# A change to a kernel

A Trainium2 kernel in raw Bass. Each change is traced through the code before it is run; then its result is given, and at the end why.

## The inputs

The reference program's inputs, by name, type and shape:

~~~text
L0_attn_x: float32 [2, 2048, 256]
L0_attn_norm_w: float32 [256]
L0_attn_in_proj_w: float32 [1024, 256]
L0_attn_conv_w: float32 [512, 4]
L0_attn_conv_b: float32 [512]
L0_attn_x_proj_w: float32 [48, 512]
L0_attn_dt_proj_w: float32 [512, 16]
L0_attn_dt_proj_b: float32 [512]
L0_attn_A_log: float32 [512, 16]
L0_attn_D: float32 [512]
L0_attn_out_proj_w: float32 [256, 512]
L0_ffn_w1_w: float32 [1024, 256]
L0_ffn_w1_s: float32 [1024]
L0_ffn_w2_w: float32 [1024, 256]
L0_ffn_w2_s: float32 [1024]
L0_ffn_h1_w: float32 [1024, 1024]
L0_ffn_h1_s: float32 [1024]
L0_ffn_h2_w: float32 [1024, 1024]
L0_ffn_h2_s: float32 [1024]
L0_ffn_w3_w: float32 [256, 1024]
L0_ffn_w3_s: float32 [256]
~~~

## The kernel

This version passes the check below. Parts that the changes do not touch are left out, as marked.

~~~python
from contextlib import ExitStack
import concourse.bass as bass
from concourse import mybir
ALU = mybir.AluOpType
ACT = mybir.ActivationFunctionType
AX = mybir.AxisListType
F32 = mybir.dt.float32
F32R = mybir.dt.float32r
I32 = mybir.dt.int32
P = 128
T = 256
TT = T // P
# ... lines 13 to 15 left out
class Steps:
    def __init__(self, sem, names):
        self.sem, self.names = sem, list(names)
        self.per_chunk = len(self.names)
    def at(self, chunk, name):
        return chunk * self.per_chunk + (2 * self.per_chunk + self.names.index(name) + 1)
    def piece(self, chunk, index):
        return chunk * (16 * self.per_chunk) + index * 16 + (2 * self.per_chunk + 1) * 16
def build(nc, x, in_proj, x_proj, dt_proj, out_proj, w1, w2, h1, h2, w3, cols, w3_s, out):
    B, L, DM = x.shape
    R, DI = dt_proj.shape
    N = (x_proj.shape[1] - R) // 2
    HID = w1.shape[1]
    CONV = 4
    DT, KM, HM = DI // P, DM // P, HID // P
# ... lines 31 to 33 left out
    at, col_at = 0, {}
# ... lines 35 to 42 left out
    with ctx:
        def sb(name, shape, dt=F32):
            return ctx.enter_context(nc.sbuf_tensor(name, shape, dt))
        def pb(name, shape):
            return ctx.enter_context(nc.psum_tensor(name, shape, F32))
# ... lines 48 to 56 stand in the diff
        w_h1 = sb("w_h1", [P, HM, HID], F32R)
        w_h2 = sb("w_h2", [P, HM, HID], F32R)
        w_3 = sb("w_3", [P, HM, DM], F32R)
        s_3 = sb("s_3", [P, DM])
        col = sb("col", [P, COLS])
# ... lines 62 to 85 stand in the diff
        xt = sb("xt", [P, TT, DM])
        o = sb("o", [P, TT, DM])
        x1_both = sb("x1", [P, 2, TT, DM])
# ... lines 89 to 103 left out
        STAGES = [(w, src, k) for w, src, n in ((w_1, w1, KM), (w_2, w2, KM), (w_h1, h1, HM), (w_h2, h2, HM))
                  for k in range(n)] + [(w_3, w3, k) for k in range(0, HM, SC // DM)]
        inexact = sb("inexact", [1, 1])
        some_inexact = sb("some_inexact", [1, 1], I32)
# ... lines 108 to 115 stand in the diff
            return col[:, col_at[name] + i:col_at[name] + i + n]
# ... lines 117 to 127 stand in the diff
                        ["hi1_1", "lo1_1", "hi2_1", "lo2_1", "out", "stats", "aggr", "w", "n1", "n2", "r",
# ... lines 129 to 146 stand in the diff
        tail_pool = Steps(sem("tail_pool"), ["lo0_0"])
# ... lines 148 to 153 stand in the diff
        end_piece_in = Steps(sem("end_piece_in"), range(END_PIECES))
        end_piece_used = Steps(sem("end_piece_used"), range(END_PIECES))
        cols_in = sem("cols_in")
        small_in = sem("small_in")
# ... lines 158 to 160 left out
        stage_marked = sem("stage_marked")
# ... lines 162 to 168 stand in the diff
        staging = [Rw[:, i * HM // 2:(i + 1) * HM // 2, :].rearrange("p a b -> p (a b)") for i in range(2)]
        staging.append(x1_both[:, :, :, :].rearrange("p i t d -> p (i t d)"))
        counts = fP[0][0:1, :, :].rearrange("p a b -> p (a b)")
        def start(eng, *steps):
            for s in steps:
                eng.sem_inc(s.sem, 2 * s.per_chunk)
# ... lines 175 to 187 left out
        HALVES = 2 * N
# ... lines 189 to 193 left out
        def slot(par, n):
            return (n + par) % 3
# ... lines 196 to 210 stand in the diff
                    return tail_vec, c - 1, "xf_lo"
                if name == "w3":
                    return end_vec, c - 2, "out"
                if name.startswith("h2"):
                    return end_act, c - 2, name
                if name.startswith("h1"):
                    return tail_act, c - 1, name
                return (tail_act if name[0] == "a" else tail_vec), c - 1, f"{name[0]}{2 * int(name[1:]) + 1}"
            assert len(USES) % 2 == 1
            at = USES.index(use) - 2
            while at >= 0:
                of_end = USES[at] == "w3" or USES[at].startswith("h2")
                if end if of_end else tail:
                    return reader(c, USES[at])
                at -= 2
            return reader(c - 1, USES[at + len(USES)])
        block = ctx.enter_context(nc.Block())
        @block.sync
        def _(sp):
            start(sp, xh_in, xt_in, out_stored, tail_piece_in, end_piece_in)
            sp.sem_inc(tail_piece_in.sem, 30 * TAIL_PIECES)
            sp.sem_inc(end_piece_in.sem, 30 * END_PIECES)
            sp.dma_start(xh[:, :, :], x_in[0]).then_inc(xh_in.sem, 16)
# ... lines 234 to 242 stand in the diff
            def load_stage(s):
                w, src, k = STAGES[s]
# ... lines 245 to 304 left out
            sp.wait_ge(out_stored.sem, out_stored.at(CHUNKS - 1, "landed"))
# ... lines 306 to 324 stand in the diff
                    pool.wait_ge(head_vec.sem, head_vec.at(h, "res"))
                    pool.wait_ge(head_act.sem, head_act.at(h, "l"))
                    pool.tensor_tensor(X[hp][:, :, :], X[hp][:, :, :], e_sp[:, :, :],
                                       ALU.add).then_inc(head_pool.sem, 1)
                if hs == 29:
                    pool.wait_ge(head_vec.sem, head_vec.at(h, "delta"))
# ... lines 331 to 339 left out
            def end_step(g, gp, hs):
                if hs == 0:
                    low_half(tail_act, g, "hi1_0").then_inc(end_pool.sem, 1)
                if hs == 12:
                    low_half(end_act, g, "hi2_0").then_inc(end_pool.sem, 1)
            def body(c, par, scan=False, head=False, tail=False, end=False, prepare=False,
# ... lines 346 to 368 stand in the diff
                    mm = pe.matmul(dst, lhs(i), rhs(i), start=(i == 0), stop=(i == k - 1))
                return mm
            def split_products(dst, w, cols_, hi, lo, k, used, landed, chunk, piece):
                for i in range(k):
                    if piece is None:
                        pe.matmul(dst, w[:, i, cols_], hi[:, i, :], start=(i == 0), stop=False)
                        mm = pe.matmul(dst, w[:, i, cols_], lo[:, i, :], start=False, stop=(i == k - 1))
                    else:
# ... lines 377 to 380 left out
                        mm = pe.matmul(dst, part, lo[:, i, :].bitcast(F32), start=False, stop=(i == k - 1))
                        if i % 2 == 1:
                            mm.then_inc(used.sem, 1)
                if piece is not None:
# ... lines 385 to 413 stand in the diff
                                              ident[:, :])
                    mm.then_inc(head_pe.sem, 1)
                if 10 <= hs < 14:
                    q = hs - 10
                    if q == 0:
                        pe.wait_ge(head_act.sem, head_act.at(h, "hT"))
                        pe.wait_ge(head_act.sem, head_act.at(h - 1, "v1"))
                    else:
                        pe.wait_ge(head_act.sem, head_act.at(h, ("hT", "u0", "u1")[q - 1]))
                    for d in range(2):
                        m = 2 * q + d
                        mm = products(hP[(q + 1) % 2][:, d, :], lambda k: w_in[:, k, m * P:(m + 1) * P],
                                      lambda k: hT[:, k, :], KM)
                    mm.then_inc(head_pe.sem, 1)
                if hs == 20:
                    pe.wait_ge(head_act.sem, head_act.at(h, "z0"))
                    products(hP[1][0:XC, 0, :], lambda k: w_x[:, k, :], lambda k: uc[hp][:, k, :],
                             DT).then_inc(head_pe.sem, 1)
# ... lines 432 to 443 stand in the diff
                    pe.wait_ge(tail_vec.sem, tail_vec.at(f, "xf_lo"))
                steps, chunk, reader = last_reader(f + 1, name)
                pe.wait_ge(steps.sem, steps.at(chunk, reader))
                for t in range(2):
                    m = 2 * i + t
                    mm = split_products(ring(1 - fp, name)[:, t, :], (w_1, w_2)[which], slice(m * P, (m + 1) * P),
# ... lines 450 to 469 left out
            def last_product(g, gp, stream, tail):
# ... lines 471 to 474 left out
                for t in range(TT):
                    dst = ring(gp, "w3")[:, t, :]
                    tok = slice(t * P, (t + 1) * P)
                    for k in range(HM):
                        if not stream:
                            pe.matmul(dst, Ghi[:, k, tok], w_3[:, k, :], start=(k == 0), stop=False)
                            mm = pe.matmul(dst, Glo[:, k, tok], w_3[:, k, :], start=False, stop=(k == HM - 1))
# ... lines 482 to 486 left out
                if stream:
                    pe.wait_ge(end_piece_used.sem, end_piece_used.at(g, END_PIECES - 1))
                    mm = pe.nop()
# ... lines 490 to 495 stand in the diff
                    for t in range(TT):
# ... lines 497 to 503 stand in the diff
                    for k in range(KM):
                        for t in range(TT):
                            mm = pe.transpose(ring(1 - fp, "xfT")[:, k, t * P:(t + 1) * P],
# ... lines 507 to 520 left out
            def end_step(g, gp, hs, tail):
# ... lines 522 to 526 left out
                if hs == 14:
                    with pe.If(some_lo[0] != 0):
                        last_product(g, gp, True, tail)
                    with pe.Else():
                        last_product(g, gp, False, tail)
            def body(c, par, scan=False, head=False, tail=False, end=False, prepare=False,
# ... lines 533 to 547 stand in the diff
                        tail_step(c - 1, 1 - par, hs)
                    if head:
# ... lines 550 to 552 left out
                    for s in stages_at(c, hs - 1):
                        pe.wait_ge(stage_marked, s + 1)
                        for i in range(2):
                            mm = pe.matmul(counts, ones[:, :], staging[s % 3][:, i * 2 * T:(i + 1) * 2 * T],
# ... lines 557 to 560 left out
                        some_lo[0] = pe.value_load(some_inexact[0:1, 0:1], min_val=0, max_val=1)
# ... lines 562 to 568 stand in the diff
            act.wait_ge(A_made, 1)
            act.mul(A[:, :], A[:, :], -1.0).then_inc(A_made, 1)
            act.wait_ge(A_made, 2)
            def round_stage(s):
                w, src, k = STAGES[s]
# ... lines 574 to 602 stand in the diff
                                       scale=sm[:, r, t:t + 1], bias=sm[:, r + 1, t:t + 1])
                return a
            def head_step(h, hp, hs):
                if hs in (3, 5):
                    i, src, w = (1, 0, "w") if hs == 3 else (2, 6, "w2")
# ... lines 608 to 617 left out
                    act.wait_ge(head_pe.sem, head_pe.at(h, "hT"))
# ... lines 619 to 627 left out
                if hs == 13:
                    act.wait_ge(head_act.sem, head_act.at(h, "u1"))
                    act.wait_ge(tail_pe.sem, tail_pe.at(h - 2, "out"))
                    for d in range(DT):
                        a = act.activation(uc[hp][:, d, :], u_ext[:, d, CONV - 1:], ACT.Identity,
                                           scale=c_("conv_w", d * CONV + CONV - 1), bias=c_("conv_b", d))
# ... lines 634 to 644 stand in the diff
                        a = act.activation(delta[hp][:, d, :], hP[q][:, i, :], ACT.Relu, bias=c_("dt_b", d))
                    a.then_inc(head_act.sem, 1)
# ... lines 647 to 653 stand in the diff
                if head:
                    act.wait_ge(head_vec.sem, head_vec.at(h, "tap2"))
                    act.activation(uc[hp][:, :, :], uc[hp][:, :, :], ACT.Silu).then_inc(head_act.sem, 1)
                    act.wait_ge(head_pe.sem, head_pe.at(h, "z0"))
                    act.activation(z[hp][:, 0:2, :], hP[1][:, :, :], ACT.Silu).then_inc(head_act.sem, 1)
                if tail:
                    act.wait_ge(tail_act.sem, tail_act.at(f, f"a{HM - 1}"))
                    for i in range(2):
                        half = slice(i * HM // 2, (i + 1) * HM // 2)
                        act.activation(Rw[:, half, :], Rw[:, half, :], ACT.Silu).then_inc(tail_act.sem, 1)
                if head:
                    act.wait_ge(head_pe.sem, head_pe.at(h, "z1"))
# ... lines 666 to 685 stand in the diff
                    if hs == 15:
                        act.wait_ge(end_pool.sem, end_pool.at(f - 1, "lo2_0"))
                        act.wait_ge(end_vec.sem, end_vec.at(f - 1, "lo2_1"))
# ... lines 689 to 696 left out
                    act.wait_ge(end_pe.sem, end_pe.at(f - 1, "w3"))
# ... lines 698 to 717 left out
            def end_step(g, gp, hs):
# ... lines 719 to 733 left out
                if hs == 18:
                    act.wait_ge(end_vec.sem, end_vec.at(g, "nmr"))
                    normed(o, o, fsm, 3).then_inc(end_act.sem, 1)
            def body(c, par, scan=False, head=False, tail=False, end=False, prepare=False,
# ... lines 738 to 749 stand in the diff
                        tail_step(c - 1, 1 - par, hs)
                    if head:
                        head_step(c + 1, 1 - par, hs)
                    if hs == 19:
                        silus(c + 1, 1 - par, c - 1, 1 - par, head, tail)
                    for s in stages_at(c, hs):
                        round_stage(s)
# ... lines 757 to 768 stand in the diff
                n = SC // src.shape[1]
# ... lines 770 to 780 left out
            def stats(steps, c, names, src, stat, mv, w):
# ... lines 782 to 788 left out
                a.then_inc(steps.sem, 1)
                dve.wait_ge(steps.sem, steps.at(c, names[1]))
# ... lines 791 to 811 stand in the diff
                    stats(head_vec, h, ("x_stats", "x_aggr"), xh, hstat, hmv, hsm[:, 0, :])
                if hs == 4:
                    r1 = mr[hp][:, 0, :]
# ... lines 815 to 840 left out
                if hs in (14, 15, 16):
# ... lines 842 to 844 left out
                    else:
                        dve.wait_ge(head_vec.sem, head_vec.at(h, f"tap{k - 1}"))
                    for d in range(DT):
# ... lines 848 to 860 stand in the diff
                                      ALU.add, ALU.add).then_inc(head_vec.sem, 1)
                    dve.wait_ge(head_vec.sem, head_vec.at(h, "t1"))
                    dve.tensor_tensor(X[hp][:, :, :], e_sp[:, :, :], X[hp][:, :, :],
# ... lines 864 to 875 left out
            def split_input(f, fp):
                dve.wait_ge(tail_act.sem, tail_act.at(f, "xf_hi"))
                dve.wait_ge(end_pe.sem, end_pe.at(f - 1, "w3"))
# ... lines 879 to 894 stand in the diff
                        a = dve.scalar_tensor_tensor(o[:, t, :], xt[:, t, :], mr[fp][:, 0, t:t + 1],
                                                     ring(1 - fp, "out")[:, t, :], ALU.mult, ALU.add)
                    a.then_inc(tail_vec.sem, 1)
                    dve.wait_ge(tail_vec.sem, tail_vec.at(f, "o_mul"))
                    for t in range(TT):
                        a = dve.tensor_scalar(o[:, t, :], o[:, t, :], mr[fp][:, 1, t:t + 1], None, ALU.add)
# ... lines 901 to 917 stand in the diff
                if 16 <= hs < 20:
                    i = hs - 16
                    if 2 * i == HM // 2 and head:
                        dve.wait_ge(head_pe.sem, head_pe.at(f + 2, "z1"))
# ... lines 922 to 932 left out
                    dve.wait_ge(end_pe.sem, end_pe.at(f - 1, "w3"))
                    split_high(tail_vec, f, "gated1", tail_vec, "hi0_1")
            def end_step(g, gp, hs):
# ... lines 936 to 940 left out
                    dve.wait_ge(end_pe.sem, end_pe.at(g, "w3"))
                    dve.tensor_tensor(o[:, :, :], ring(gp, "w3")[:, :, :],
                                      s_3[:, None, :].broadcast_to([P, TT, DM]), ALU.mult).then_inc(end_vec.sem, 1)
# ... lines 944 to 949 left out
                if hs == 19:
                    dve.wait_ge(end_act.sem, end_act.at(g, "norm"))
                    dve.tensor_tensor(x1[gp][:, :, :], x1[gp][:, :, :], o[:, :, :], ALU.add).then_inc(end_vec.sem, 1)
            def body(c, par, scan=False, head=False, tail=False, end=False, prepare=False,
# ... lines 954 to 966 stand in the diff
                        end_step(c - 2, par, hs)
                    if tail:
# ... lines 969 to 982 left out
def kernel(**inputs):
# ... lines 984 to 989 left out
    A, F = "L0_attn_", "L0_ffn_"
# ... lines 991 to 1011 left out
~~~

## The check

Each version is built for the chip and then run in the instruction-level simulator with its race detector on. The run must end, and the outputs must be finite and agree with the reference within bounds. A version can fail by a data race, a semaphore race, a deadlock, NaN or inf, wrong values, a read of memory that it has not written, or a refusal by the build. The simulator fills memory that was never written with NaN and refuses most reads of bytes that still belong to an earlier tile.

## Change 1, to the kernel above

~~~diff
--- before.py
+++ after.py
@@ -48,9 +48,10 @@
         def sem(name):
             return ctx.enter_context(nc.semaphore(name))
         w_in = sb("w_in", [P, KM, 2 * DI])
-        XC = 4 * N + R
+        AT_DT, AT_C = 2 * 32, 3 * 32
+        XC = AT_C + N
         w_x = sb("w_x", [P, DT, XC])
-        w_dt = sb("w_dt", [XC, DI])[4 * N:XC, :]
+        w_dt = sb("w_dt", [AT_DT + R, DI])[AT_DT:AT_DT + R, :]
         w_out = sb("w_out", [P, DT, DM])
         w_1 = sb("w_1", [P, KM, HID], F32R)
         w_2 = sb("w_2", [P, KM, HID], F32R)
@@ -62,24 +63,25 @@
         A = sb("A", [P, DT * N])
         ident = sb("ident", [P, P])
         ones = sb("ones", [P, 1])
-        pick = sb("pick", [4 * N, 2 * N], F32R)
         xh = sb("xh", [P, TT, DM])
         u_ext = sb("u_ext", [P, DT, CONV - 1 + T])
         uc = [sb(f"uc{i}", [P, DT, T]) for i in range(2)]
         z = [sb(f"z{i}", [P, DT, T]) for i in range(2)]
         delta = [sb(f"delta{i}", [P, DT, T]) for i in range(2)]
         X = [sb(f"X{i}", [P, DT, T]) for i in range(2)]
-        BC = [sb(f"BC{i}", [4 * N, T], F32R) for i in range(2)]
+        xdbl = sb("xdbl", [XC, T])
+        CT = [sb(f"CT{i}", [P, TT, N]) for i in range(2)]
         e_sp = sb("e_sp", [P, DT, T])
         hn = e_sp[:, 0:2, :]
         hT = e_sp[:, 2:4, :]
-        dtx = e_sp[4 * N:XC, 3, :]
+        dtx = xdbl[AT_DT:AT_DT + R, :]
         hstat = sb("hstat", [P, TT, 6])
         hmv = sb("hmv", [P, TT, 2])
         hsm = sb("hsm", [P, 14, TT])
-        dA = [sb(f"dA{i}", [P, DT, T]) for i in range(2)]
-        Bs = sb("Bs", [P, T])
-        Cs = sb("Cs", [P, T])
+        LOADS, PER_LOAD = 8, N // 8
+        Bs = sb("Bs", [P, 2, PER_LOAD, T])
+        b_rows = nc.dram_tensor("b_rows", [2, N * T], F32, kind="Internal")
+        acc = sb("acc", [P, TT, DI])
         S = [sb(f"S{i}", [P, DT, T]) for i in range(3)]
         gate = sb("gate", [P, 1])
         carry = sb("carry", [P, N, DT])
@@ -108,8 +110,8 @@
         LAYER_PIECES = HM * HM // 2
         TAIL_PIECES = 2 * HM + LAYER_PIECES
         END_PIECES = LAYER_PIECES + TT * HM
-        yP = pb("yP", [P, DT, T])
-        bP = [pb(f"bP{i}", [P, 2, T]) for i in range(2)]
+        dA = [pb(f"dA{i}", [P, 2, T]) for i in range(2)]
+        sT = [pb(f"sT{i}", [P, DI]) for i in range(TT)]
         hP = [pb(f"hP{i}", [P, 2, T]) for i in range(2)]
         fP = [pb(f"fP{i}", [P, 2, T]) for i in range(2)]
         def c_(name, i, n=1):
@@ -117,11 +119,12 @@
         head_vec = Steps(sem("head_vec"),
                          ["x_stats", "x_aggr", "w", "n1", "n2", "r1", "q1", "q2", "w2", "nmr1",
                           "m1", "m2", "r2", "r12", "nmr12", "halo", "tap0", "tap1", "tap2",
-                          "bc_hi", "bc_lo", "t1", "res", "delta"])
+                          "t1", "res", "delta"])
         scan_vec = Steps(sem("scan_vec"),
-                         [f"{k}{n}" for n in range(N) for k in ("s0_", "s1_", "s2_", "s3_", "carry", "g")])
+                         [f"{k}{n}" for n in range(N) for k in ("d01_", "d23_")])
+        acc_vec = Steps(sem("acc_vec"), [f"y{t}_{n}" for n in range(N) for t in range(TT)])
         tail_vec = Steps(sem("tail_vec"),
-                         ["y_d", "yz", "o_mul", "o_add", "o_stats", "o_aggr", "o_w", "o_n1", "o_n2",
+                         ["y_d0", "y_d1", "yz", "o_mul", "o_add", "o_stats", "o_aggr", "o_w", "o_n1", "o_n2",
                           "o_r", "o_nmr", "x1", "x_stats", "x_aggr", "x_w", "x_n1", "x_n2", "x_r",
                           "x_nmr", "xf_lo"] + [f"b{m}" for m in range(HM)] + ["gated0", "gated1", "hi0_1", "lo0_1"])
         end_vec = Steps(sem("end_vec"),
@@ -129,18 +132,17 @@
                          "nmr", "sum"])
         head_act = Steps(sem("head_act"),
                          ["ln1", "ex1", "ln2", "ex2", "hn", "hT", "u0", "u1", "cbase", "silu", "z0", "z1",
-                          "dtx", "v0", "v1", "e", "l"])
-        scan_act = Steps(sem("scan_act"),
-                         [f"{k}{n}" for n in range(N) for k in ("b", "e0_", "e1_", "e2_", "e3_", "c")])
+                          "dtx", "v0", "v1", "e", "ct", "l"])
+        decay_act = Steps(sem("decay_act"), [f"{k}{n}" for n in range(N) for k in ("e01_", "e23_")])
+        carry_act = Steps(sem("carry_act"), [f"h{n}" for n in range(N)])
         tail_act = Steps(sem("tail_act"),
                          ["o_ln", "o_ex", "o_norm", "x_ln", "x_ex", "xf", "xf_hi"] + [f"a{m}" for m in range(HM)]
                          + ["silu0", "silu1", "hi0_0"] + [f"h1_{m}" for m in range(HM)] + ["gelu1_0", "hi1_0", "gelu1_1"])
         end_act = Steps(sem("end_act"), [f"h2_{m}" for m in range(HM)] + ["gelu2_0", "hi2_0", "gelu2_1", "ln", "ex", "norm"])
-        head_pe = Steps(sem("head_pe"), ["hT", "u0", "u1", "z0", "z1", "xp", "d0", "d1"])
-        bcast_pe = Steps(sem("bcast_pe"), [f"b{n}" for n in range(N)])
-        sum_pe = Steps(sem("sum_pe"), [f"y{n}" for n in range(N)])
+        head_pe = Steps(sem("head_pe"), ["hT", "u0", "u1", "z0", "z1", "xp", "d0", "d1", "cT"])
+        turn_pe = Steps(sem("turn_pe"), [f"t{t}_{n}" for n in range(N) for t in range(TT)])
         tail_pe = Steps(sem("tail_pe"),
-                        ["out", "xfT"] + [f"{branch}{i}" for i in range(HM // 2) for branch in "ab"] + [f"h1_{m}" for m in range(HM)])
+                        ["yT0", "yT1", "out", "xfT"] + [f"{branch}{i}" for i in range(HM // 2) for branch in "ab"] + [f"h1_{m}" for m in range(HM)])
         end_pe = Steps(sem("end_pe"), [f"h2_{m}" for m in range(HM)] + ["w3"])
         head_pool = Steps(sem("head_pool"), ["log1p", "X"])
         scan_pool = Steps(sem("scan_pool"), [f"dBu{n}" for n in range(N)])
@@ -148,6 +150,8 @@
         end_pool = Steps(sem("end_pool"), ["lo1_0", "lo2_0"])
         xh_in = Steps(sem("xh_in"), ["dma"] * 15 + ["landed"])
         xt_in = Steps(sem("xt_in"), ["dma"] * 15 + ["landed"])
+        b_stored = Steps(sem("b_stored"), ["dma"] * 15 + ["landed"])
+        b_in = [Steps(sem(f"b_in{i}"), range(LOADS // 2)) for i in range(2)]
         out_stored = Steps(sem("out_stored"), ["dma"] * 15 + ["landed"])
         tail_piece_in = Steps(sem("tail_piece_in"), range(TAIL_PIECES))
         tail_piece_used = Steps(sem("tail_piece_used"), range(TAIL_PIECES))
@@ -162,7 +166,7 @@
         stage_counted = sem("stage_counted")
         flag_set = sem("flag_set")
         ident_made = sem("ident_made")
-        pick_made = sem("pick_made")
+        gaps_clear = sem("gaps_clear")
         A_made = sem("A_made")
         carry_clear = sem("carry_clear")
         SMALL, LATE = 5, 2
@@ -196,15 +200,17 @@
         def slot_before(c, par, n):
             for m in range(n - 1, -1, -1):
                 if slot(par, m) == slot(par, n):
-                    return c, f"y{m}"
+                    return c, m
             for m in range(N - 1, -1, -1):
                 if slot(1 - par, m) == slot(par, n):
-                    return c - 1, f"y{m}"
-        USES = (["out"] + [f"h2_{m}" for m in range(HM)] + ["xfT", "w3"] + [f"{branch}{i}" for i in range(HM // 2) for branch in "ab"] + [f"h1_{m}" for m in range(HM)])
+                    return c - 1, m
+        USES = (["yT0", "yT1", "h2_0", "h2_1", "out"] + [f"h2_{m}" for m in range(2, HM)] + ["xfT", "w3"] + [f"{branch}{i}" for i in range(HM // 2) for branch in "ab"] + [f"h1_{m}" for m in range(HM)])
         def ring(par, use):
             return fP[(par + USES.index(use)) % 2]
         def last_reader(c, use, tail=True, end=True):
             def reader(c, name):
+                if name[:2] == "yT":
+                    return tail_vec, c - 1, f"y_d{name[2]}"
                 if name == "out":
                     return tail_vec, c - 1, "o_mul"
                 if name == "xfT":
@@ -234,9 +240,10 @@
             sp.dma_start(col[:, :], cols).then_inc(cols_in, 16)
             sp.dma_start(w_in[:, :, :], in_proj.rearrange("(k p) n -> p k n", p=P)).then_inc(small_in, 16)
             xp = x_proj.rearrange("(k p) n -> p k n", p=P)
-            sp.dma_start(w_x[:, :, 4 * N:XC], xp[:, :, 0:R]).then_inc(small_in, 16)
-            sp.dma_start(w_x[:, :, 0:2 * N], xp[:, :, R:R + 2 * N]).then_inc(small_in, 16)
-            sp.dma_start(w_x[:, :, 2 * N:4 * N], xp[:, :, R:R + 2 * N]).then_inc(small_in, 16)
+            sp.wait_ge(gaps_clear, 1)
+            sp.dma_start(w_x[:, :, AT_DT:AT_DT + R], xp[:, :, 0:R]).then_inc(small_in, 16)
+            sp.dma_start(w_x[:, :, 0:N], xp[:, :, R:R + N]).then_inc(small_in, 16)
+            sp.dma_start(w_x[:, :, AT_C:XC], xp[:, :, R + N:R + 2 * N]).then_inc(small_in, 16)
             sp.dma_start(w_dt, dt_proj).then_inc(small_in, 16)
             sp.dma_start(w_out[:, :, :], out_proj.rearrange("(k p) n -> p k n", p=P)).then_inc(late_in, 16)
             sp.dma_start(s_3[:, :], w3_s.partition_broadcast(P)).then_inc(late_in, 16)
@@ -306,19 +313,24 @@
         @block.gpsimd
         def _(pool):
             start(pool, head_pool, scan_pool, tail_pool, end_pool)
+            pool.memset(w_x[:, :, :], 0.0).then_inc(gaps_clear, 1)
             pool.memset(ones[:, :], 1.0).then_inc(ident_made, 1)
             pool.memset(ident[:, :], 0.0).then_inc(ident_made, 1)
             pool.wait_ge(ident_made, 2)
             pool.affine_select(out=ident[:, :], in_=ident[:, :], compare_op=ALU.not_equal, fill=1.0,
                                base=0, pattern=[[-1, P]], channel_multiplier=1).then_inc(ident_made, 1)
             def front(c, par, n):
-                pool.wait_ge(scan_act.sem, scan_act.at(c, f"b{n}"))
+                if n % PER_LOAD == 0:
+                    q = n // PER_LOAD
+                    pool.wait_ge(b_in[q % 2].sem, b_in[q % 2].piece(c, q // 2))
                 if n == 0:
                     pool.wait_ge(head_pool.sem, head_pool.at(c, "X"))
-                before, read = slot_before(c, par, n)
-                pool.wait_ge(sum_pe.sem, sum_pe.at(before, read))
+                before, m = slot_before(c, par, n)
+                pool.wait_ge(turn_pe.sem, turn_pe.at(before, f"t{TT - 1}_{m}"))
+                pool.wait_ge(carry_act.sem, carry_act.at(before, f"h{m}"))
+                row = Bs[:, n // PER_LOAD % 2, n % PER_LOAD, :]
                 pool.tensor_tensor(S[slot(par, n)][:, :, :], X[par][:, :, :],
-                                   Bs[:, None, :].broadcast_to([P, DT, T]),
+                                   row[:, None, :].broadcast_to([P, DT, T]),
                                    ALU.mult).then_inc(scan_pool.sem, 1)
             def head_step(h, hp, hs):
                 if hs == 27:
@@ -346,23 +358,22 @@
                      seq_start=None, head_seq_start=None, j=None):
                 for hs in range(HALVES):
                     n = hs // 2
-                    if scan and hs % 2 == 0 and n + 1 < N:
-                        front(c, par, n + 1)
-                    if head and hs == HALVES - 2:
-                        front(c + 1, 1 - par, 0)
+                    if scan and hs % 2 == 1 and n + 2 < N:
+                        front(c, par, n + 2)
                     if end:
                         end_step(c - 2, par, hs)
                     if tail:
                         tail_step(c - 1, 1 - par, hs)
                     if head:
                         head_step(c + 1, 1 - par, hs)
+                    if head and hs >= HALVES - 2:
+                        front(c + 1, 1 - par, hs - (HALVES - 2))
             iterate(pool, body)
         @block.tensor
         def _(pe):
-            start(pe, head_pe, bcast_pe, sum_pe, tail_pe, end_pe, tail_piece_used, end_piece_used)
+            start(pe, head_pe, turn_pe, tail_pe, end_pe, tail_piece_used, end_piece_used)
             pe.wait_ge(ident_made, 3)
             pe.wait_ge(small_in, 16 * SMALL)
-            pe.wait_ge(pick_made, 1)
             some_lo = [None]
             def products(dst, lhs, rhs, k):
                 for i in range(k):
@@ -385,29 +396,21 @@
                     pe.wait_ge(used.sem, used.at(chunk, piece + k // 2 - 1))
                     mm = pe.nop()
                 return mm
-            def bcast(c, par, n):
-                if n == 0:
-                    pe.wait_ge(head_vec.sem, head_vec.at(c, "bc_lo"))
-                if n >= 2:
-                    pe.wait_ge(scan_act.sem, scan_act.at(c, f"c{n - 2}"))
+            def turn(c, par, n, t):
+                if t == 0:
+                    pe.wait_ge(scan_vec.sem, scan_vec.at(c, f"d23_{n}"))
+                if n > 0:
+                    pe.wait_ge(acc_vec.sem, acc_vec.at(c, f"y{t}_{n - 1}"))
                 else:
-                    pe.wait_ge(scan_act.sem, scan_act.at(c - 1, f"c{N - 2 + n}"))
-                for i, r in ((0, n), (1, N + n)):
-                    mm = pe.matmul(bP[n % 2][:, i, :], pick[:, r:r + 1].broadcast_to([4 * N, P]), BC[par][:, :],
-                                   start=True, stop=True)
-                mm.then_inc(bcast_pe.sem, 1)
-            def state_sum(c, par, n):
-                pe.wait_ge(scan_vec.sem, scan_vec.at(c, f"g{n}"))
-                if n == 0:
-                    pe.wait_ge(tail_vec.sem, tail_vec.at(c - 1, "y_d"))
-                for i in range(DT // 2):
-                    mm = pe.matmul(yP[:, 2 * i:2 * i + 2, :], ident[:, :], S[slot(par, n)][:, 2 * i:2 * i + 2, :],
-                                   start=(n == 0), stop=(n == N - 1))
-                mm.then_inc(sum_pe.sem, 1)
+                    pe.wait_ge(acc_vec.sem, acc_vec.at(c - 1, f"y{t}_{N - 1}"))
+                for d in range(DT):
+                    mm = pe.transpose(sT[t][:, d * P:(d + 1) * P], S[slot(par, n)][:, d, t * P:(t + 1) * P],
+                                      ident[:, :])
+                mm.then_inc(turn_pe.sem, 1)
             def head_step(h, hp, hs):
                 if hs == 8:
                     pe.wait_ge(head_act.sem, head_act.at(h, "hn"))
-                    pe.wait_ge(head_act.sem, head_act.at(h - 1, "v0"))
+                    pe.wait_ge(head_act.sem, head_act.at(h - 1, "ct"))
                     for k in range(KM):
                         for t in range(TT):
                             mm = pe.transpose(hP[0][:, k, t * P:(t + 1) * P], hn[:, t, k * P:(k + 1) * P],
@@ -432,12 +435,15 @@
                 if hs == 22:
                     pe.wait_ge(head_act.sem, head_act.at(h, "dtx"))
                     for q in range(2):
-                        if q == 1:
-                            pe.wait_ge(head_vec.sem, head_vec.at(h, "bc_lo"))
                         for d in range(2):
                             m = 2 * q + d
                             mm = pe.matmul(hP[q][:, d, :], w_dt[:, m * P:(m + 1) * P], dtx, start=True, stop=True)
                         mm.then_inc(head_pe.sem, 1)
+                if hs == 25:
+                    pe.wait_ge(head_act.sem, head_act.at(h, "v0"))
+                    for t in range(TT):
+                        mm = pe.transpose(hP[0][:, t, 0:XC], xdbl[:, t * P:(t + 1) * P], ident[0:XC, 0:XC])
+                    mm.then_inc(head_pe.sem, 1)
             def branch(f, fp, which, i, stream):
                 name = f"{'ab'[which]}{i}"
                 if name == "a0":
@@ -490,6 +496,16 @@
                 mm.then_inc(end_pe.sem, 1)
             def tail_step(f, fp, hs):
                 if hs == 2:
+                    for i in range(2):
+                        steps, chunk, name = last_reader(f + 1, f"yT{i}")
+                        pe.wait_ge(steps.sem, steps.at(chunk, name))
+                        for t in range(TT):
+                            pe.wait_ge(acc_vec.sem, acc_vec.at(f, f"y{t}_{N - 1}"))
+                            for d in range(2):
+                                mm = pe.transpose(ring(1 - fp, f"yT{i}")[:, d, t * P:(t + 1) * P],
+                                                  acc[:, t, (2 * i + d) * P:(2 * i + d + 1) * P], ident[:, :])
+                        mm.then_inc(tail_pe.sem, 1)
+                if hs == 4:
                     pe.wait_ge(tail_vec.sem, tail_vec.at(f, "yz"))
                     steps, chunk, name = last_reader(f + 1, "out")
                     pe.wait_ge(steps.sem, steps.at(chunk, name))
@@ -497,7 +513,7 @@
                         mm = products(ring(1 - fp, "out")[:, t, :], lambda k: z[fp][:, k, t * P:(t + 1) * P],
                                       lambda k: w_out[:, k, :], DT)
                     mm.then_inc(tail_pe.sem, 1)
-                if hs == 11:
+                if hs == 13:
                     pe.wait_ge(tail_act.sem, tail_act.at(f, "xf"))
                     steps, chunk, name = last_reader(f + 1, "xfT")
                     pe.wait_ge(steps.sem, steps.at(chunk, name))
@@ -533,15 +549,10 @@
                      seq_start=None, head_seq_start=None, j=None):
                 for hs in range(HALVES):
                     n = hs // 2
-                    if hs % 2 == 1:
-                        if scan and n + 2 < N:
-                            bcast(c, par, n + 2)
-                        if head and n + 2 >= N:
-                            bcast(c + 1, 1 - par, n + 2 - N)
-                        if scan and n > 0:
-                            state_sum(c, par, n - 1)
-                    if tail and hs == 0:
-                        state_sum(c - 1, 1 - par, N - 1)
+                    if scan and n > 0:
+                        turn(c, par, n - 1, hs % 2)
+                    if tail and n == 0:
+                        turn(c - 1, 1 - par, N - 1, hs % 2)
                     if end:
                         end_step(c - 2, par, hs, tail)
                     if tail:
@@ -562,7 +573,9 @@
             iterate(pe, body)
         @block.scalar
         def _(act):
-            start(act, head_act, scan_act, tail_act, end_act)
+            start(act, head_act, decay_act, carry_act, tail_act, end_act, b_stored, b_in[0], b_in[1])
+            for landed in b_in:
+                act.sem_inc(landed.sem, 30 * (LOADS // 2))
             act.wait_ge(cols_in, 16)
             act.preload_act_table_set(LN_EXP)
             act.activation(A[:, :], c_("A_log", 0, DT * N), ACT.Exp).then_inc(A_made, 1)
@@ -574,29 +587,38 @@
                 n = SC // src.shape[1]
                 act.wait_ge(stage_in[s % 3], 16 * (s // 3 + 1))
                 act.copy(w[:, k:k + n, :], staging[s % 3].rearrange("p (k n) -> p k n", k=n)).then_inc(stage_hi, 1)
-            def front(c, par, n, first):
-                if first:
-                    act.wait_ge(bcast_pe.sem, bcast_pe.at(c, f"b{n}"))
-                    if n >= 1:
-                        act.wait_ge(scan_pool.sem, scan_pool.at(c, f"dBu{n - 1}"))
-                    else:
-                        act.wait_ge(scan_pool.sem, scan_pool.at(c - 1, f"dBu{N - 1}"))
-                    act.copy(Bs[:, :], bP[n % 2][:, 0, :]).then_inc(scan_act.sem, 1)
-                    if n == 0:
-                        act.wait_ge(head_vec.sem, head_vec.at(c, "delta"))
-                for d in ((0, 1) if first else (2, 3)):
-                    if n >= 2:
-                        act.wait_ge(scan_vec.sem, scan_vec.at(c, f"s{d}_{n - 2}"))
-                    else:
-                        act.wait_ge(scan_vec.sem, scan_vec.at(c - 1, f"s{d}_{N - 2 + n}"))
-                    act.activation(dA[n % 2][:, d, :], delta[par][:, d, :], ACT.Exp,
-                                   scale=A[:, d * N + n:d * N + n + 1]).then_inc(scan_act.sem, 1)
-            def copy_C(c, n):
+            def front(c, par, n, half):
+                if half == 0 and n == 0:
+                    act.wait_ge(head_vec.sem, head_vec.at(c, "delta"))
+                read = ("d01_", "d23_")[half]
                 if n >= 1:
-                    act.wait_ge(scan_vec.sem, scan_vec.at(c, f"g{n - 1}"))
+                    act.wait_ge(scan_vec.sem, scan_vec.at(c, f"{read}{n - 1}"))
                 else:
-                    act.wait_ge(scan_vec.sem, scan_vec.at(c - 1, f"g{N - 1}"))
-                act.copy(Cs[:, :], bP[n % 2][:, 1, :]).then_inc(scan_act.sem, 1)
+                    act.wait_ge(scan_vec.sem, scan_vec.at(c - 1, f"{read}{N - 1}"))
+                for i in range(2):
+                    d = 2 * half + i
+                    a = act.activation(dA[half][:, i, :], delta[par][:, d, :], ACT.Exp,
+                                       scale=A[:, d * N + n:d * N + n + 1])
+                a.then_inc(decay_act.sem, 1)
+            def keep(c, par, n):
+                act.wait_ge(scan_vec.sem, scan_vec.at(c, f"d23_{n}"))
+                act.copy(carry[:, n, :], S[slot(par, n)][:, :, T - 1]).then_inc(carry_act.sem, 1)
+            def store_B(h, hp):
+                act.wait_ge(head_act.sem, head_act.at(h, "dtx"))
+                for landed in b_in:
+                    act.wait_ge(landed.sem, landed.piece(h - 2, LOADS // 2 - 1))
+                act.dma_start(b_rows[hp, :].rearrange("(n t) -> n t", n=N), xdbl[0:N, :]).then_inc(b_stored.sem, 16)
+            def load_B(h, hp, q):
+                if q == 0:
+                    act.wait_ge(b_stored.sem, b_stored.at(h, "landed"))
+                last = (q + 1) * PER_LOAD - 1 - 2 * PER_LOAD
+                if last >= 0:
+                    act.wait_ge(scan_pool.sem, scan_pool.at(h, f"dBu{last}"))
+                else:
+                    act.wait_ge(scan_pool.sem, scan_pool.at(h - 1, f"dBu{N + last}"))
+                row = b_rows[hp, q * PER_LOAD * T:(q + 1) * PER_LOAD * T]
+                act.dma_start(Bs[:, q % 2, :, :].rearrange("p n t -> p (n t)"),
+                              row.partition_broadcast(P)).then_inc(b_in[q % 2].sem, 16)
             def normed(dst, src, sm, r):
                 for t in range(TT):
                     a = act.activation(dst[:, t, :], src[:, t, :], ACT.Identity,
@@ -634,11 +656,16 @@
                     a.then_inc(head_act.sem, 1)
                 if hs == 21:
                     act.wait_ge(head_pe.sem, head_pe.at(h, "xp"))
-                    act.wait_ge(tail_vec.sem, tail_vec.at(h - 2, "gated1"))
-                    act.copy(dtx, hP[1][4 * N:XC, 0, :]).then_inc(head_act.sem, 1)
+                    act.wait_ge(head_pe.sem, head_pe.at(h - 1, "cT"))
+                    act.wait_ge(b_stored.sem, b_stored.at(h - 1, "landed"))
+                    act.copy(xdbl[:, :], hP[1][0:XC, 0, :]).then_inc(head_act.sem, 1)
+                if hs == 22:
+                    store_B(h, hp)
                 if hs in (23, 24):
                     q = hs - 23
-                    act.wait_ge(head_pe.sem, head_pe.at(h, "d1"))
+                    if q == 0:
+                        act.wait_ge(tail_vec.sem, tail_vec.at(h - 2, "gated1"))
+                    act.wait_ge(head_pe.sem, head_pe.at(h, f"d{q}"))
                     for i in range(2):
                         d = 2 * q + i
                         act.activation(e_sp[:, d, :], hP[q][:, i, :], ACT.Abs, bias=c_("dt_b", d))
@@ -647,7 +674,12 @@
                 if hs == 24:
                     act.wait_ge(head_act.sem, head_act.at(h, "v1"))
                     act.activation(e_sp[:, :, :], e_sp[:, :, :], ACT.Exp, scale=-1.0).then_inc(head_act.sem, 1)
+                if hs in (24, 28):
+                    load_B(h, hp, (hs - 24) // 4)
                 if hs == 26:
+                    act.wait_ge(head_pe.sem, head_pe.at(h, "cT"))
+                    act.wait_ge(acc_vec.sem, acc_vec.at(h - 2, f"y{TT - 1}_{N - 1}"))
+                    act.copy(CT[hp][:, :, :], hP[0][:, :, AT_C:XC]).then_inc(head_act.sem, 1)
                     act.wait_ge(head_vec.sem, head_vec.at(h, "res"))
                     act.activation(e_sp[:, :, :], e_sp[:, :, :], ACT.Ln, bias=1.0).then_inc(head_act.sem, 1)
             def silus(h, hp, f, fp, head, tail):
@@ -666,20 +698,20 @@
                     act.activation(z[hp][:, 2:4, :], hP[0][:, :, :], ACT.Silu).then_inc(head_act.sem, 1)
                 act.preload_act_table_set(LN_EXP)
             def tail_step(f, fp, hs):
-                if hs in (5, 8):
-                    s, src = ("o", 0) if hs == 5 else ("x", 5)
+                if hs in (7, 10):
+                    s, src = ("o", 0) if hs == 7 else ("x", 5)
                     act.wait_ge(tail_vec.sem, tail_vec.at(f, f"{s}_w"))
                     act.activation(tsm[:, src + 1, :], tsm[:, src, :], ACT.Ln).then_inc(tail_act.sem, 1)
                     act.wait_ge(tail_act.sem, tail_act.at(f, f"{s}_ln"))
                     act.activation(tsm[:, src + 2, :], tsm[:, src + 1, :], ACT.Exp,
                                    scale=-0.5).then_inc(tail_act.sem, 1)
-                if hs == 6:
+                if hs == 8:
                     act.wait_ge(tail_vec.sem, tail_vec.at(f, "o_nmr"))
                     normed(o, o, tsm, 3).then_inc(tail_act.sem, 1)
-                if hs == 10:
+                if hs == 12:
                     act.wait_ge(tail_vec.sem, tail_vec.at(f, "x_nmr"))
                     normed(o, x1[fp], tsm, 8).then_inc(tail_act.sem, 1)
-                if hs == 12:
+                if hs == 14:
                     act.wait_ge(tail_pe.sem, tail_pe.at(f, "xfT"))
                     act.copy(xfT_hi, ring(1 - fp, "xfT")[:, :, :]).then_inc(tail_act.sem, 1)
                 if 15 <= hs < 19:
@@ -738,12 +770,16 @@
                      seq_start=None, head_seq_start=None, j=None):
                 for hs in range(HALVES):
                     n = hs // 2
-                    if scan and hs % 2 == 0:
-                        copy_C(c, n)
+                    if scan and hs % 2 == 0 and n > 0:
+                        keep(c, par, n - 1)
+                    if tail and hs == 0:
+                        keep(c - 1, 1 - par, N - 1)
+                    if scan and hs % 4 == 0 and hs < 24:
+                        load_B(c, par, 2 + hs // 4)
                     if scan and n + 1 < N:
-                        front(c, par, n + 1, hs % 2 == 0)
+                        front(c, par, n + 1, hs % 2)
                     if head and hs >= HALVES - 2:
-                        front(c + 1, 1 - par, 0, hs % 2 == 0)
+                        front(c + 1, 1 - par, 0, hs % 2)
                     if end:
                         end_step(c - 2, par, hs)
                     if tail:
@@ -757,12 +793,9 @@
             iterate(act, body)
         @block.vector
         def _(dve):
-            start(dve, head_vec, scan_vec, tail_vec, end_vec)
+            start(dve, head_vec, scan_vec, acc_vec, tail_vec, end_vec)
             dve.memset(carry[:, :, :], 0.0).then_inc(carry_clear, 1)
             dve.wait_ge(carry_clear, 1)
-            dve.wait_ge(ident_made, 3)
-            dve.tensor_tensor(pick[:, :], ident[0:4 * N, 0:2 * N], ident[0:4 * N, 2 * N:4 * N],
-                              ALU.add).then_inc(pick_made, 1)
             dve.wait_ge(cols_in, 16)
             def mark_stage(s):
                 w, src, k = STAGES[s]
@@ -791,21 +824,28 @@
                 dve.tensor_scalar(w, mv[:, :, 1], LN_EPS, None, ALU.add).then_inc(steps.sem, 1)
             def minus_mean(dst, mv, r):
                 return dve.scalar_tensor_tensor(dst, mv[:, :, 0], -1.0, r, ALU.mult, ALU.mult)
-            def back(c, par, n, first):
+            def back(c, par, n, half):
                 s = S[slot(par, n)]
-                if first:
+                if half == 0:
                     dve.wait_ge(scan_pool.sem, scan_pool.at(c, f"dBu{n}"))
-                for d in ((0, 1) if first else (2, 3)):
-                    dve.wait_ge(scan_act.sem, scan_act.at(c, f"e{d}_{n}"))
-                    dve.tensor_tensor_scan(s[:, d, :], dA[n % 2][:, d, :], s[:, d, :],
-                                           carry[:, n, d:d + 1], ALU.mult, ALU.add).then_inc(scan_vec.sem, 1)
-                if not first:
-                    dve.wait_ge(scan_vec.sem, scan_vec.at(c, f"s{DT - 1}_{n}"))
-                    dve.tensor_copy(carry[:, n, :], s[:, :, T - 1]).then_inc(scan_vec.sem, 1)
-                    dve.wait_ge(scan_vec.sem, scan_vec.at(c, f"carry{n}"))
-                    dve.wait_ge(scan_act.sem, scan_act.at(c, f"c{n}"))
-                    dve.tensor_tensor(s[:, :, :], s[:, :, :], Cs[:, None, :].broadcast_to([P, DT, T]),
-                                      ALU.mult).then_inc(scan_vec.sem, 1)
+                    dve.wait_ge(carry_act.sem, carry_act.at(c - 1, f"h{n}"))
+                dve.wait_ge(decay_act.sem, decay_act.at(c, f"{('e01_', 'e23_')[half]}{n}"))
+                for i in range(2):
+                    d = 2 * half + i
+                    a = dve.tensor_tensor_scan(s[:, d, :], dA[half][:, i, :], s[:, d, :],
+                                               carry[:, n, d:d + 1], ALU.mult, ALU.add)
+                a.then_inc(scan_vec.sem, 1)
+            def gather(c, par, n, t):
+                dve.wait_ge(turn_pe.sem, turn_pe.at(c, f"t{t}_{n}"))
+                y, w = acc[:, t, :], CT[par][:, t, n:n + 1]
+                if n == 0:
+                    dve.wait_ge(head_act.sem, head_act.at(c, "ct"))
+                    dve.wait_ge(tail_pe.sem, tail_pe.at(c - 1, "yT1"))
+                    a = dve.tensor_scalar(y, sT[t][:, :], w, None, ALU.mult)
+                else:
+                    dve.wait_ge(acc_vec.sem, acc_vec.at(c, f"y{t}_{n - 1}"))
+                    a = dve.scalar_tensor_tensor(y, sT[t][:, :], w, y, ALU.mult, ALU.add)
+                a.then_inc(acc_vec.sem, 1)
             def head_step(h, hp, hs, first):
                 if hs == 3:
                     dve.wait_ge(xh_in.sem, xh_in.at(h, "landed"))
@@ -848,13 +888,6 @@
                         a = dve.scalar_tensor_tensor(uc[hp][:, d, :], u_ext[:, d, k:k + T],
                                                      c_("conv_w", d * CONV + k), uc[hp][:, d, :], ALU.mult, ALU.add)
                     a.then_inc(head_vec.sem, 1)
-                if hs == 21:
-                    dve.wait_ge(head_act.sem, head_act.at(h, "dtx"))
-                    dve.tensor_copy(BC[hp][:, :], hP[1][0:4 * N, 0, :]).then_inc(head_vec.sem, 1)
-                    dve.wait_ge(head_vec.sem, head_vec.at(h, "bc_hi"))
-                    lo = slice(2 * N, 4 * N)
-                    dve.tensor_tensor(BC[hp][lo, :], hP[1][lo, 0, :], BC[hp][lo, :].bitcast(F32),
-                                      ALU.subtract).then_inc(head_vec.sem, 1)
                 if hs == 25:
                     dve.wait_ge(head_act.sem, head_act.at(h, "e"))
                     dve.tensor_scalar(X[hp][:, :, :], e_sp[:, :, :], 1.0, -1.0,
@@ -879,16 +912,17 @@
                 dve.tensor_tensor(xfT_lo, ring(1 - fp, "xfT")[:, :, :], xfT_hi.bitcast(F32),
                                   ALU.subtract).then_inc(tail_vec.sem, 1)
             def tail_step(f, fp, hs, head):
-                if hs == 0:
-                    dve.wait_ge(sum_pe.sem, sum_pe.at(f, f"y{N - 1}"))
-                    for d in range(DT):
-                        a = dve.scalar_tensor_tensor(uc[fp][:, d, :], uc[fp][:, d, :], c_("D", d), yP[:, d, :],
-                                                     ALU.mult, ALU.add)
-                    a.then_inc(tail_vec.sem, 1)
-                    dve.wait_ge(tail_vec.sem, tail_vec.at(f, "y_d"))
+                if hs == 2:
+                    for i in range(2):
+                        dve.wait_ge(tail_pe.sem, tail_pe.at(f, f"yT{i}"))
+                        for d in (2 * i, 2 * i + 1):
+                            a = dve.scalar_tensor_tensor(uc[fp][:, d, :], uc[fp][:, d, :], c_("D", d),
+                                                         ring(1 - fp, f"yT{i}")[:, d % 2, :], ALU.mult, ALU.add)
+                        a.then_inc(tail_vec.sem, 1)
+                    dve.wait_ge(tail_vec.sem, tail_vec.at(f, "y_d1"))
                     dve.tensor_tensor(z[fp][:, :, :], uc[fp][:, :, :], z[fp][:, :, :],
                                       ALU.mult).then_inc(tail_vec.sem, 1)
-                if hs == 4:
+                if hs == 6:
                     dve.wait_ge(xt_in.sem, xt_in.at(f, "landed"))
                     dve.wait_ge(tail_pe.sem, tail_pe.at(f, "out"))
                     for t in range(TT):
@@ -901,17 +935,17 @@
                     a.then_inc(tail_vec.sem, 1)
                     dve.wait_ge(tail_vec.sem, tail_vec.at(f, "o_add"))
                     stats(tail_vec, f, ("o_stats", "o_aggr"), o, tstat, tmv, tsm[:, 0, :])
-                if hs == 5:
+                if hs == 7:
                     dve.wait_ge(tail_act.sem, tail_act.at(f, "o_ex"))
                     newton(tail_vec, f, ("o_n1", "o_n2", "o_r"), tsm, 0, tsm[:, 3, :])
                     minus_mean(tsm[:, 4, :], tmv, tsm[:, 3, :]).then_inc(tail_vec.sem, 1)
-                if hs == 7:
+                if hs == 9:
                     dve.wait_ge(tail_act.sem, tail_act.at(f, "o_norm"))
                     dve.wait_ge(out_stored.sem, out_stored.at(f - 2, "landed"))
                     dve.tensor_tensor(x1[fp][:, :, :], xt[:, :, :], o[:, :, :], ALU.add).then_inc(tail_vec.sem, 1)
                     dve.wait_ge(tail_vec.sem, tail_vec.at(f, "x1"))
                     stats(tail_vec, f, ("x_stats", "x_aggr"), x1[fp], tstat, tmv, tsm[:, 5, :])
-                if hs == 9:
+                if hs == 11:
                     dve.wait_ge(tail_act.sem, tail_act.at(f, "x_ex"))
                     newton(tail_vec, f, ("x_n1", "x_n2", "x_r"), tsm, 5, tsm[:, 8, :])
                     minus_mean(tsm[:, 9, :], tmv, tsm[:, 8, :]).then_inc(tail_vec.sem, 1)
@@ -954,13 +988,26 @@
                      seq_start=None, head_seq_start=None, j=None):
                 if seq_start is not None:
                     with dve.If(seq_start):
+                        dve.wait_ge(carry_act.sem, carry_act.at(c - 1, f"h{N - 1}"))
                         dve.memset(carry[:, :, :], 0.0).then_inc(carry_clear, 1)
                     with dve.Else():
                         dve.memset(gate[:, :], 0.0).then_inc(carry_clear, 1)
                     dve.wait_ge(carry_clear, j + 2)
                 for hs in range(HALVES):
+                    n = hs // 2
                     if scan:
-                        back(c, par, hs // 2, hs % 2 == 0)
+                        back(c, par, n, hs % 2)
+                    if hs % 2 == 0:
+                        if scan and n >= 2:
+                            gather(c, par, n - 2, 1)
+                        if tail and n == 0:
+                            gather(c - 1, 1 - par, N - 2, 1)
+                    else:
+                        if scan and n >= 1:
+                            gather(c, par, n - 1, 0)
+                        if tail and n == 0:
+                            gather(c - 1, 1 - par, N - 1, 0)
+                            gather(c - 1, 1 - par, N - 1, 1)
                     if tail and hs == 15:
                         split_input(c - 1, 1 - par)
                     if end:
~~~

### Trace

1. Hunks in order.
   - Constants: `AT_DT`=64, `AT_C`=96, `XC = AT_C + N`; `w_x` reshaped, the `w_dt` line rewritten.
   - Buffers: `pick`, `BC`, `Cs` and SBUF `dA` go; `xdbl`, `CT`, a two-half `Bs`, DRAM `b_rows` and `acc` come; `dtx` moves to `xdbl`.
   - PSUM: `yP`, `bP` go; `dA`, `sT` come.
   - Semaphores: step lists renamed; `b_stored`, `b_in`, `gaps_clear` come, `pick_made` goes.
   - `slot_before`, `USES`, `last_reader`: `yT0`, `yT1` added.
   - SP: weight loads wait for `gaps_clear`.
   - Pool: `memset` of `w_x`; `front` runs two states ahead.
   - PE: `turn`, `cT` and `yT` replace `bcast` and `state_sum`; `out` moves from hs 2 to 4, `xfT` from 11 to 13.
   - ACT: `front`, `keep`, `store_B`, `load_B`, `CT` copy; tail steps move by 2.
   - DVE: `back`, `gather`; tail steps move by 2, so `o_mul` goes from hs 4 to 6.

2. Sizes. `hs == HALVES - 2` beside literals up to 29 fits N=16, HALVES=32. `hT` as two rows of T for KM gives DM=256; the four `d` per scan give DT=4. Staging widths (`x1_both` 2·2·256 = HM/2·256) give HM=8. PSUM: `dA` 2 banks, `sT` 2 (512 fp32 each), `hP` 2, `fP` 2, total 8. It fits. SBUF shrinks: 8 KiB of `dA` alone leaves, against 4 KiB of `acc` and a few smaller growths.

3. Are the gaps in `w_x` written? Pool clears all of it and SP waits `gaps_clear` before the three column loads. Columns 16–63 and 80–95 stay zero. `hP[1][0:XC]` is therefore written on all 112 rows, and `xdbl` too. `dtx` and `w_dt` both start at partition 64. Still five small loads, so `16 * SMALL` holds.

4. `b_in` counts: per_chunk is 4; `start` gives 8 and the extra increment 120, together 128. `piece(0,0)` = 144, `piece(-1,3)` = 128. Can two loads on one semaphore overlap? Load q=2 waits for `dBu1`, whose Pool instruction waited for load 0. Load 0 of the next chunk waits for `dBu13`, which used load 6. The Trainium skill's DMA page warns against sharing a semaphore between DMAs in flight; here only one per half is in flight. `store_B` waits until the loads of h-2 landed, and load 0 waits for `b_stored`.

5. Slots. For par 1→0, `slot(0,1)`=1 was last n=15 of the chunk before, so Pool at hs 31 waits for `t1_15` and `h15`. Those come in the next body: PE hs 1, ACT hs 0. ACT at hs 0 runs `keep` before `load_B(...,2)`, which waits for `dBu1`. PE `turn(15,1)` needs `y1_14` (DVE hs 0); DVE hs 0 needs `dBu0` and `e01_0`, both issued earlier. No cycle in the printed lines. A middle trip, q=6 at ACT hs 16, waits `dBu9`: Pool hs 15, after `h6` (ACT hs 14) and `t1_6` (PE hs 15). It closes.

6. Scan buffers. ACT rewrites `dA[half]` only after `d01_`/`d23_` of n-1. `carry` is written by `keep` after `d23_n`, read after `h{n}` of c-1; the sequence reset waits for `h15`. `acc_vec` order: y0_0 at hs 3, y1_0 at hs 4, ..., y0_14 at 31, y1_14 at next hs 0, y0_15 and y1_15 at hs 1. That matches the list. `sT[t]` is rewritten only after `y{t}_{n-1}`. `gather` n=0 waits for `yT1` before overwriting `acc`. Each DVE operation takes one PSUM tensor.

7. `hP[0]`: `cT` waits for `v0`; the next `hT` waits for `ct`. ACT order v0, v1, e, ct, l matches the list.

8. Ring: 29 uses, odd. `yT0` waits for index 27, `h1_6` of the body before, in the same bank; `h2_0` waits for `y_d0`, `h2_1` for `y_d1`. The left-out half-steps of `h2_0` and `h2_1` must lie between hs 2 and `out`; the new order of `USES` assumes that.

9. The moved tail steps: does each operand still hold chunk f's data two half-steps later? `xt`: its last reader is still `x1`; its reload wait is left out. `uc[fp]` is rewritten at hs 13 after `tail_pe` "out" of h-2, still later than hs 4. `o` is read by `xfT` before `w3` on PE, and the end step writes it after `w3`. `mr[fp]` remains.

10. `mr`. In DVE's body c, the tail handles f=c-1 and the `1 - par` passed as fp, and the head handles h=c+1 with hp of the same parity. So `mr[hp]` and `mr[fp]` are one buffer. The head has `if hs == 4: r1 = mr[hp][:, 0, :]`, beside the steps "n1", "n2", "r1" and "nmr1": there the reciprocal deviation of chunk c+1 is formed. The old tail read `mr[fp][:, 0, t:t + 1]` in `o_mul` at hs 4, the same half-step, and had to come ahead of the head's write. The new tail reads it at hs 6.

11. Middle trip, c=2: at hs 4 DVE forms r1 of chunk 3 in `mr[1]`; at hs 6 `o_mul` of chunk 1 computes `xt * mr[1][:, 0] + out`, taking chunk 3's scale for chunk 1's rows. `o_add` then takes `mr[1][:, 1]`, the matching slot for the negative mean times scale. Could a third buffer save it? No: both sides index with the same value `1 - par`. Could the head's hs 4 run after the tail's hs 6? No: both are in the one DVE program, half-step by half-step. The body of the hs 4 block after `r1 =` is left out, but a local named r1 for that slice beside the step "r1" leaves little else than the destination.

12. Would this show as a race instead? Writer and reader are both on DVE, two half-steps apart, and head steps between wait on their own results in the style printed ("t1" then the wait). The values are finite deviations of another chunk, so no NaN. Chunks whose body has no head (the last two) come out right; earlier ones do not.

13. Ranking. Waits, banks and counts close in the printed lines. The certain fault is the stale-by-overwrite `mr`: the residual's normalisation takes the statistics of tokens 512 positions later. Row statistics differ per token, so the error should exceed a bound for fp32 work. The forecast is finite, wrong output.

Verdict before the run: it gives wrong values (chance of passing: 8 in 100).

### Result

The version passed the check.

## Why change 1 passed

A near version failed with a semaphore race:

~~~text
SemaphoreRace: Pool (I-1346) waits for semaphore $121 b_in >= 272, which can be met by Activation (I-10942) (incremented it to 272) and also by Activation (I-10951) (incremented it to 288): on hardware the wait may pass after either.
~~~

From that version to this one (the hunks that bear on the fault; 3 others are left out):

~~~diff
--- before.py
+++ after.py
@@ -152,5 +152,5 @@
         xt_in = Steps(sem("xt_in"), ["dma"] * 15 + ["landed"])
         b_stored = Steps(sem("b_stored"), ["dma"] * 15 + ["landed"])
-        b_in = Steps(sem("b_in"), range(LOADS))
+        b_in = [Steps(sem(f"b_in{i}"), range(LOADS // 2)) for i in range(2)]
         out_stored = Steps(sem("out_stored"), ["dma"] * 15 + ["landed"])
         tail_piece_in = Steps(sem("tail_piece_in"), range(TAIL_PIECES))
@@ -322,5 +322,6 @@
             def front(c, par, n):
                 if n % PER_LOAD == 0:
-                    pool.wait_ge(b_in.sem, b_in.piece(c, n // PER_LOAD))
+                    q = n // PER_LOAD
+                    pool.wait_ge(b_in[q % 2].sem, b_in[q % 2].piece(c, q // 2))
                 if n == 0:
                     pool.wait_ge(head_pool.sem, head_pool.at(c, "X"))
@@ -574,6 +574,7 @@
         @block.scalar
         def _(act):
-            start(act, head_act, decay_act, carry_act, tail_act, end_act, b_stored, b_in)
-            act.sem_inc(b_in.sem, 30 * LOADS)
+            start(act, head_act, decay_act, carry_act, tail_act, end_act, b_stored, b_in[0], b_in[1])
+            for landed in b_in:
+                act.sem_inc(landed.sem, 30 * (LOADS // 2))
             act.wait_ge(cols_in, 16)
             act.preload_act_table_set(LN_EXP)
@@ -605,6 +606,6 @@
             def store_B(h, hp):
                 act.wait_ge(head_act.sem, head_act.at(h, "dtx"))
-                for q in range(LOADS):
-                    act.wait_ge(b_in.sem, b_in.piece(h - 2, q))
+                for landed in b_in:
+                    act.wait_ge(landed.sem, landed.piece(h - 2, LOADS // 2 - 1))
                 act.dma_start(b_rows[hp, :].rearrange("(n t) -> n t", n=N), xdbl[0:N, :]).then_inc(b_stored.sem, 16)
             def load_B(h, hp, q):
@@ -618,5 +619,5 @@
                 row = b_rows[hp, q * PER_LOAD * T:(q + 1) * PER_LOAD * T]
                 act.dma_start(Bs[:, q % 2, :, :].rearrange("p n t -> p (n t)"),
-                              row.partition_broadcast(P)).then_inc(b_in.sem, 16)
+                              row.partition_broadcast(P)).then_inc(b_in[q % 2].sem, 16)
             def normed(dst, src, sm, r):
                 for t in range(TT):
~~~

The place that could most easily have broken is the counting of the `Bs` loads. In the near version all eight loads raised one `b_in`. There `start` gives 16 and the extra increment 240, so `piece(0, 0)` is 272. The first load brings 272 and the second, into the other half of `Bs`, brings 288. Nothing holds the second until the first has landed or until Pool's wait for the first has passed, so Pool's wait for 272 can be met by either; that is the message.

The message reports one such case, and the Trainium skill's DMA page gives the rule: two DMAs in flight must not share a semaphore when a wait counts only the earlier one, since that count may be filled by the later one's engines.

The passing version raises `b_in[q % 2]`. Its first count is 8 + 120 + 16 = 144. Within one half the loads are chained by `act.wait_ge(scan_pool.sem, scan_pool.at(h, f"dBu{last}"))`: load 2 waits for `dBu1`, and that Pool product itself came after the wait for load 0. Across chunks load 0 waits for `dBu13`, which used load 6. So one load per semaphore is in flight, and `store_B` needs only the last piece of each half.

On a chip. No chip run of this version is shown, and a pass in the simulator leaves that open.

The trace in hindsight. Steps 10 to 13 went wrong. From `r1 = mr[hp][:, 0, :]` steps 10 to 12 took a write at hs 4 that spoils the later read `mr[fp][:, 0, t:t + 1]`, and step 13 called it certain. No printed line writes `mr`; a name and a slice show a view. Step 10 also states the arguments with which DVE's body calls its tail and head steps, but those calls are in left-out lines; the other engines' calls, `split_input(c - 1, 1 - par)` and the `gather(c - 1, 1 - par, ...)` calls suggest them. The pass shows the outputs within the bounds; it does not tell whether the write is elsewhere or its effect is small. The passing version keeps the moved read, so the suspected overlap is neither shown nor excluded by printed lines. It deserved to be ranked as possible.

Step 4 did reach the real risk: its 128, 144, `dBu1` and `dBu13` recount correctly, and it names the shared-semaphore warning. That closed check, with steps 5 and 6, supported a pass, and an inference from unprinted lines should not have been set above it as certain.

Step 3 gives columns 16–63 and 80–95 as zero. The second range needs R = 16, which the input list gives with `L0_attn_dt_proj_w`: float32 [512, 16].

To carry over. When a change adds DMA loads into alternating buffer halves, check that each load which a wait on its semaphore does not count comes after that wait or after the counted loads have landed, by following the wait that holds it back. A view taken of a buffer is not proof of a write at that point.
